# A change to a kernel

A Trainium2 kernel in Tile. Each change is traced through the code before it is run; then its result is given, and at the end why.

## The inputs

From the reference program:

~~~python
kernel_name = 'mk_sandwich_d1_jaxref_r4_36db59'
~~~

The reference program's inputs, by name, type and shape:

~~~text
L0_attn_x: float32 [8, 512, 512]
L0_attn_W_dkv: float32 [512, 128]
L0_attn_b_dkv: float32 [128]
L0_attn_W_dq: float32 [512, 128]
L0_attn_b_dq: float32 [128]
L0_attn_W_uk: float32 [128, 0]
L0_attn_b_uk: float32 [0]
L0_attn_W_uv: float32 [128, 512]
L0_attn_b_uv: float32 [512]
L0_attn_W_uq: float32 [128, 0]
L0_attn_b_uq: float32 [0]
L0_attn_W_qr: float32 [128, 512]
L0_attn_b_qr: float32 [512]
L0_attn_W_kr: float32 [512, 512]
L0_attn_b_kr: float32 [512]
L0_attn_W_o: float32 [512, 512]
L0_attn_b_o: float32 [512]
L0_ffn_SU_ug: float32 [512]
L0_ffn_SU_dp: float32 [2048]
L0_ffn_Wscale_ug: float32 [4096]
L0_ffn_Wscale_dp: float32 [512]
L0_ffn_W_up: float32 [2048, 512]
L0_ffn_W_gate: float32 [2048, 512]
L0_ffn_W_down: float32 [512, 2048]
~~~

## The kernel

This version passes the check below. Parts that the changes do not touch are left out, as marked.

~~~python
import math
from contextlib import ExitStack
import concourse.bass as bass
import concourse.tile as tile
from concourse import mybir
from concourse.bass import ds, ts
from concourse.masks import make_identity
from concourse._compat import with_exitstack
F32 = mybir.dt.float32
BF16 = mybir.dt.bfloat16
I32 = mybir.dt.int32
AF = mybir.ActivationFunctionType
ALU = mybir.AluOpType
AX = mybir.AxisListType
P = 128
NB, S, D = 8, 512, 512
DH, GH = 32, 4
NK = D // P
NT = S // P
INTER = 2048
NI = INTER // P
EPS = 1e-5
QSCALE = 1.0 / math.sqrt(DH)
C_BDKV, C_BDQ, C_BKR, C_BQR = 0, 1, 2, 6
# ... lines 25 to 45 left out
):
    nc = tc.nc
    PSUM = bass.MemoryType.PSUM
    const = ctx.enter_context(tc.tile_pool(name="const", bufs=1))
    stat = ctx.enter_context(tc.tile_pool(name="stat", bufs=12))
    dram = ctx.enter_context(tc.tile_pool(name="x1", bufs=1, space=bass.MemoryType.DRAM))
    x1d = [dram.tile([S, D], F32, name=f"x1d{b}", tag=f"x1d{b}") for b in range(NB)]
# ... lines 53 to 59 left out
    wsdp_bc = const.tile([P, D], F32, name="wsdp_bc")
    su = const.tile([P, NK, 1], F32, name="su")
    wsu = const.tile([P, NI], F32, name="wsu")
    bqs = const.tile([P, NK], F32, name="bqs")
    def scales():
        nc.vector.tensor_scalar_mul(bqs, pv[:, C_BQR : C_BQR + NK], QSCALE)
        nc.vector.tensor_scalar_mul(su[:, :, 0], pv[:, C_SU : C_SU + NK], 1.0 / math.sqrt(D))
# ... lines 67 to 70 left out
    qkv = ctx.enter_context(tc.tile_pool(name="a_qkv", bufs=2))
    xpool = ctx.enter_context(tc.tile_pool(name="a_x", bufs=1))
    xt_p = ctx.enter_context(tc.tile_pool(name="a_xt", bufs=2))
    def bn(dst, src, name):
        st = stat.tile([P, 6], F32, tag="st", name=f"st_{name}")
        nc.vector.bn_stats(out=st, in_=src)
        nc.vector.bn_aggr(out=dst, in_=st)
# ... lines 78 to 91 left out
    NP = NB // 2
# ... lines 93 to 97 left out
    wdd = dram.tile([P, NI * D], F32, name="wdd", tag="wdd")
    def room_of(u, name):
        pool, tag = (xpool, "x") if u % 3 == 0 else (xt_p, "xT")
        return pool.tile([P, NT, D], F32, tag=tag, name=name).rearrange("p t d -> p (t d)")
    def load_unit(p, i, what):
        t = room_of(units.index((p, i, what)), f"w_{p}_{i}_{what}")
        w = t.rearrange("p (s k m) -> p s k m", k=2, m=P)
        wt[p, i, what] = w
        for h in range(2):
            nc.sync.dma_start(
                out=w[:, 2 * h : 2 * h + 2].rearrange("p s k m -> p (s k) m"),
                in_=wsrc[what][:, ts(i + h * NH, P)].rearrange("(k p) m -> p k m", p=P),
# ... lines 110 to 116 left out
    rows = [(b, t) for b in range(NB) for t in range(NT)]
    room = {}
    xrow, xflat, xb = {}, {}, {}
    def in_load(j):
        b, t = rows[j]
        xrow[j] = room["xin"](f"xin_{b}_{t}")
        nc.sync.dma_start(out=xrow[j], in_=x1d[b][ts(t, P), :])
# ... lines 124 to 127 left out
    def in_shift(j):
        xr_, mv, rs = xrow[j]
        xrow[j] = xr_, rs, shift_of(mv, rs, 1, f"f{j}")
    def in_norm(j):
        xr_, rs, sh = xrow[j]
        nc.scalar.activation(xr_, xr_, AF.Identity, bias=sh[:, 0:1], scale=rs[:, 0:1])
        xrow[j] = xr_
    def in_step(j, had, n):
        if had:
            in_had(j)
            if j + 2 < n:
                in_shift(j + 2)
            return
        in_flip(j)
        if j + 3 < n:
            in_load(j + 3)
        if j + 1 < n:
            in_norm(j + 1)
        if j + 2 < n:
            in_stats(j + 2)
    def in_flip(j):
        ps = room["bank"](f"fxt_{j}").rearrange("p (k q) -> p k q", k=NK)
        for k in range(NK):
            nc.tensor.transpose(ps[:, k, :], xrow[j][:, ts(k, P)], ident)
        xflat[j] = room["flat"](f"xflat_{j}")
        nc.vector.tensor_mul(xflat[j], ps, su.to_broadcast([P, NK, P]))
    def in_had(j):
        b, t = rows[j]
        if t == 0:
            if b < 4:
                xb[b] = qkv.tile([P, NK, S], F32, tag=("kT", "qT")[b % 2], name=f"xb_{b}")
            else:
                xb[b] = home[b - 4] if b < 6 else xb[b - 6]
        ps = room["bank"](f"fxh_{j}").rearrange("p (k q) -> p k q", k=NK)
        nc.tensor.matmul(ps, lhsT=h128, rhs=xflat[j], start=True, stop=True)
# ... lines 163 to 169 left out
        d = xb[b][:, :, ts(t, P)]
# ... lines 171 to 173 left out
    def operand(p, k):
# ... lines 175 to 179 left out
        if p == 0 and k < 2:
            home.append(qkv.tile([P, NT, D], F32, tag="v", name=f"T{k + 1}"))
        if p == 0:
            o[f"T{k + 1}"] = home[k % 2][:, 2 * (k // 2) : 2 * (k // 2) + 2]
        else:
            b, half = [(0, 0), (0, 1), (1, 1), (1, 0)][k]
            o[f"T{k + 1}"] = xb[2 * p - 2 + b][:, 2 * half : 2 * half + 2]
        a, b = [(b12, b11), (b22, o.get("T1")), (b22, b12), (b21, o.get("T2"))][k]
        nc.vector.tensor_sub(o[f"T{k + 1}"], a, b)
    with ExitStack() as actx:
        wa = actx.enter_context(tc.tile_pool(name="wa", bufs=1))
        row = actx.enter_context(tc.tile_pool(name="a_row", bufs=4))
        cproj = actx.enter_context(tc.tile_pool(name="a_c", bufs=1))
        rp = actx.enter_context(tc.tile_pool(name="a_rope", bufs=3))
        pp = actx.enter_context(tc.tile_pool(name="a_p", bufs=1))
        fo = actx.enter_context(tc.tile_pool(name="a_fold", bufs=1))
        op = actx.enter_context(tc.tile_pool(name="a_o", bufs=2))
        sm = actx.enter_context(tc.tile_pool(name="a_sm", bufs=2))
        ps_s = actx.enter_context(tc.tile_pool(name="ps_s", bufs=3, space=PSUM))
        ps_o = actx.enter_context(tc.tile_pool(name="ps_o", bufs=1, space=PSUM))
        ps_f = actx.enter_context(tc.tile_pool(name="ps_f", bufs=1, space=PSUM))
        rdram = actx.enter_context(
            tc.tile_pool(name="rd", bufs=2, space=bass.MemoryType.DRAM)
        )
        actx.enter_context(tc.manual_schedule())
        xs, xr = {}, {}
        def load_x(b, by=1):
            xs[b] = xpool.tile([P, NT, D], F32, tag="x", name=f"x{b}")
            xv = x[b].rearrange("(c p) d -> p c d", p=P)
            for c in range(0, NT, by):
                nc.sync.dma_start(out=xs[b][:, c : c + by, :], in_=xv[:, c : c + by, :])
        def load_row(b, t):
            if b < NB - 1:
                xr[b, t] = row.tile([P, D], F32, tag="xr", name=f"xr_{b}_{t}", bufs=2)
            else:
                xr[b, t] = fo.tile(
                    [P, D], F32, tag="wwza"[t], name=f"xr_{b}_{t}", bufs=2 - t // 2
                )
            nc.sync.dma_start(out=xr[b, t], in_=x[b, ts(t, P), :])
        nc.vector.memset(wsdp_bc, 1.0)
        busy = ps_f.tile([P, S], F32, tag="f", name="busy")
        def keep_busy(n):
            for _ in range(n):
                nc.tensor.matmul(
                    busy[:, 0:P], lhsT=wsdp_bc[:, 0:P], rhs=wsdp_bc[:, P : 2 * P], start=True, stop=True
                )
        load_x(0)
        keep_busy(11)
        wdkv_sb = wa.tile([P, NK, P], F32, name="wdkv_sb")
        wdq_sb = wa.tile([P, NK, P], F32, name="wdq_sb")
        wkr_sb = wa.tile([P, NK, D], F32, name="wkr_sb")
        wuv_sb = wa.tile([P, D], F32, name="wuv_sb")
        wqr_sb = wa.tile([P, D], F32, name="wqr_sb")
        wo_sb = wa.tile([P, NK, D], F32, name="wo_sb")
        cs = wa.tile([P, 2, S], F32, name="cs")
        nc.sync.dma_start(out=wkr_sb, in_=wkr.rearrange("(k p) m -> p k m", p=P))
        nc.sync.dma_start(out=wdq_sb, in_=wdq.rearrange("(k p) m -> p k m", p=P))
        nc.sync.dma_start(out=wqr_sb, in_=wqr)
        nc.sync.dma_start(out=cs, in_=rope)
        ident_b = wa.tile([P, P], BF16, name="ident_b")
        ones_b = wa.tile([P, P], BF16, name="ones_b")
        ones_f = wa.tile([P, DH], F32, name="ones_f")
        bo3 = wa.tile([P, D], BF16, name="bo3")
        parts = []
        for i in range(2):
            parts.append(wa.tile([P, NT, GH, DH], BF16, name=f"parts{i}"))
        swap = [(i + DH // 2) % DH for i in range(DH)]
        xn, xT, cT, qT, kT, vv = {}, {}, {}, {}, {}, {}
        end = []
        def bank(wide, name):
            if wide or end:
                return ps_s.tile([P, 2, S], F32, tag="s", name=name)[:, 0, :]
            return ps_f.tile([P, S], F32, tag="f", name=name)
        made, small = [], []
        def out_bias_in():
            lin = row.tile([P, S], F32, tag="y", name="bo_in")
            nc.sync.dma_start(out=lin, in_=b_o.partition_broadcast(P))
# ... lines 257 to 262 left out
            made.append((lin, rep, repv))
        def out_bias():
            lin, rep, repv = made.pop()
            ps = bank(False, "ps_bo")
            for k in range(NK):
                nc.tensor.matmul(
                    ps, lhsT=repv[:, k, :], rhs=wo_sb[:, k, :], start=(k == 0), stop=(k == NK - 1)
                )
            nc.scalar.copy(rep, ps)
            small.append(lambda: nc.vector.tensor_add(lin, rep, lin))
            hi = row.tile([P, S], F32, tag="y", name="bo_hi")
            def upper_row():
                nc.vector.tensor_single_scalar(
                    hi.bitcast(I32), lin.bitcast(I32), -65536, op=ALU.bitwise_and
                )
            def keep(src, r):
                if r == 0:
                    nc.vector.tensor_scalar_mul(bo3, src, ident[:, 0:1])
                else:
                    nc.vector.scalar_tensor_tensor(
                        bo3, src, ident[:, r : r + 1], bo3, ALU.mult, ALU.add
                    )
            for r in range(2):
                small.append(upper_row)
                small.append(lambda r=r: keep(hi, r))
                small.append(lambda: nc.vector.tensor_sub(lin, lin, hi))
            small.append(lambda: keep(lin, 2))
        stats = {}
        def x_stats(b, t):
            if t == 0:
                stats[b] = stat.tile([P, NT, 2], F32, tag="mvx", name=f"mvx_{b}")
            bn(stats[b][:, t, :], xs[b][:, t, :], f"x{b}_{t}")
            if t == NT - 1:
                stats[b] = stats[b], inverse_std(stats[b], NT, f"x{b}")
# ... lines 297 to 299 left out
        def x_norm(b, t):
            rs, sh = stats[b]
            xn[b, t] = row.tile([P, D], F32, tag="xn", name=f"xn_{b}_{t}", bufs=3)
            nc.scalar.activation(
                xn[b, t], xs[b][:, t, :], AF.Identity, bias=sh[:, t : t + 1], scale=rs[:, t : t + 1]
            )
        def x_flip(b, t, wide=False):
            if t == 0:
                xT[b] = xt_p.tile([P, NK, S], F32, tag="xT", name=f"xT_{b}")
            ps = bank(wide, f"xt_{b}_{t}").rearrange("p (k q) -> p k q", k=NK)
            for k in range(NK):
                nc.tensor.transpose(ps[:, k, :], xn[b, t][:, ts(k, P)], ident)
            def leave():
                nc.scalar.copy(xT[b][:, :, ts(t, P)], ps)
            if wide:
                return leave
            leave()
        def compress(b, what, wide=False):
            w, col = {"ckv": (wdkv_sb, C_BDKV), "cq": (wdq_sb, C_BDQ)}[what]
            ps = bank(wide, f"ps_{what}_{b}")
            for k in range(NK):
                nc.tensor.matmul(
                    ps, lhsT=w[:, k, :], rhs=xT[b][:, k, :], start=(k == 0), stop=(k == NK - 1)
                )
            c = cproj.tile([P, S], F32, tag=what, name=f"{what}_{b}")
            nc.scalar.activation(c, ps, AF.Identity, bias=pv[:, col : col + 1])
            cT[b, what] = c
        def rotate(dst, ps, bias, scale, name, first=None, second=None):
            lin = rp.tile([P, S], F32, tag="lin", name=f"lin_{name}")
            nc.scalar.activation(lin, ps, AF.Identity, bias=bias, scale=scale)
            rotation(dst, lin, name, first, second)
        def rotation(dst, lin, name, first=None, second=None):
            def rest():
                rot = rp.tile([P, S], F32, tag="rot", name=f"rot_{name}", bufs=2)
                nc.vector.stream_shuffle(rot, lin, swap)
                (first or nc.gpsimd).tensor_mul(lin, lin, cs[:, 0, :])
                (second or nc.gpsimd).tensor_mul(rot, rot, cs[:, 1, :])
# ... lines 337 to 345 stand in the diff
            ps = bank(wide, f"ps_k_{b}_{g}")
            for k in range(NK):
                nc.tensor.matmul(
                    ps,
                    lhsT=wkr_sb[:, k, ts(g, P)],
                    rhs=xT[b][:, k, :],
                    start=(k == 0),
                    stop=(k == NK - 1),
                )
            rotate(
                kT[b][:, g, :], ps, pv[:, C_BKR + g : C_BKR + g + 1], 1.0, f"k{b}_{g}",
            )
        def query(b, g, wide=False):
            if g == 0:
                qT[b] = qkv.tile([P, NK, S], F32, tag="qT", name=f"qT_{b}")
            ps = bank(wide, f"ps_q_{b}_{g}")
            nc.tensor.matmul(
                ps, lhsT=wqr_sb[:, ts(g, P)], rhs=cT[b, "cq"], start=True, stop=True
            )
            rotate(
                qT[b][:, g, :], ps, bqs[:, g : g + 1], QSCALE, f"q{b}_{g}",
                *([nc.vector] * 2 if wide and b == g == 0 else []),
            )
        def value(b, t, wide=False):
            if t == 0:
                vv[b] = qkv.tile([P, NT, D], F32, tag="v", name=f"v_{b}")
            ps = bank(wide, f"ps_v_{b}_{t}")
            nc.tensor.matmul(
                ps, lhsT=cT[b, "ckv"][:, ts(t, P)], rhs=wuv_sb, start=True, stop=True
            )
            nc.scalar.copy(vv[b][:, t, :], ps)
        NF = D // 16
        folds = []
        def fold_load(n):
            w = fo.tile([P, NI, NF], F32, tag="w", name=f"fw_{n}", bufs=2)
            nc.sync.dma_start(
                out=w, in_=w_downT[:, ts(n, NF)].rearrange("(c p) m -> p c m", p=P)
            )
            folds.append((n, w))
        def fold(wide=False):
            n, w = folds.pop(0)
            ps = bank(wide, f"fd_{n}").rearrange("p (c m) -> p c m", c=NI)
            nc.tensor.matmul(ps, lhsT=h128, rhs=w, start=True, stop=True)
            z = fo.tile([P, NI, NF], F32, tag="z", name=f"fz_{n}")
            nc.scalar.copy(z, ps)
            fold_levels(n, w, z)
        def fold_levels(n, w, z):
            a = fo.tile([P, NI, NF], F32, tag="a", name=f"fa_{n}")
            def level(src, dst, h):
                sv = src.rearrange("p (a t b) n -> p a t (b n)", t=2, b=h)
                dv = dst.rearrange("p (a t b) n -> p a t (b n)", t=2, b=h)
                nc.vector.tensor_add(dv[:, :, 0, :], sv[:, :, 0, :], sv[:, :, 1, :])
                nc.vector.tensor_sub(dv[:, :, 1, :], sv[:, :, 0, :], sv[:, :, 1, :])
            def keep():
                nc.sync.dma_start(
                    out=wdd.rearrange("p (c m) -> p c m", c=NI)[:, :, ts(n, NF)], in_=w
                )
            levels.extend(
                [
                    lambda: level(z, a, 1),
                    lambda: level(a, z, 2),
                    lambda: level(z, a, 4),
                    lambda: level(a, w, 8),
                    keep,
                ]
            )
        levels = []
        HC = S // 2
        split_in_two = {}
        def half(h, ps, fn, b, what):
            cols = ts(h, HC)
            if fn is fold:
                n, w = folds[0]
                if h == 0:
                    split_in_two["z"] = fo.tile([P, NI, NF], F32, tag="z", name=f"fz_{n}")
                z = split_in_two["z"]
                blocks = ts(h, NI // 2)
                pv_ = ps.rearrange("p (c m) -> p c m", m=NF)
                nc.tensor.matmul(pv_, lhsT=h128, rhs=w[:, blocks, :], start=True, stop=True)
                def leave():
                    nc.scalar.copy(z[:, blocks, :], pv_)
                    if h == 1:
                        folds.pop(0)
                        fold_levels(n, w, z)
                return leave
            if fn is value:
                if what == h == 0:
                    vv[b] = qkv.tile([P, NT, D], F32, tag="v", name=f"v_{b}")
                nc.tensor.matmul(
# ... lines 435 to 440 stand in the diff
                w, bias = wkr_sb[:, :, ts(what, P)], pv[:, C_BKR + what : C_BKR + what + 1]
                if h == 0:
                    split_in_two["k"] = rp.tile([P, S], F32, tag="lin", name=f"lin_k{b}_{what}")
                dst = split_in_two["k"]
            else:
                w, col = {"ckv": (wdkv_sb, C_BDKV), "cq": (wdq_sb, C_BDQ)}[what]
                bias = pv[:, col : col + 1]
                if h == 0:
                    cT[b, what] = cproj.tile([P, S], F32, tag=what, name=f"{what}_{b}")
                dst = cT[b, what]
            for k in range(NK):
                nc.tensor.matmul(
                    ps, lhsT=w[:, k, :], rhs=xT[b][:, k, cols], start=k == 0, stop=k == NK - 1
                )
            def leave():
                nc.scalar.activation(dst[:, cols], ps, AF.Identity, bias=bias)
                if fn is key and h == 1:
                    rotation(kT[b][:, what, :], dst, f"k{b}_{what}")
            return leave
        brow, nms, pt, o_ps, o_sb, rec = {}, {}, {}, {}, {}, {}
        NG = NB * NK
        def row_max(n, qc):
            b, g = divmod(n, NK)
            if qc == 0:
                nms[n] = sm.tile([P, NT, GH], F32, tag="nm", name=f"nm_{n}")
            sp = [
                ps_s.tile([P, 2, S], F32, tag="s", name=f"s_{n}_{qc}_{h}") for h in range(2)
            ]
            for j in range(GH):
                rows = slice(j * DH, (j + 1) * DH)
                nc.tensor.matmul(
                    sp[j // 2][:, j % 2, :],
                    lhsT=qT[b][rows, g, ts(qc, P)],
# ... lines 474 to 495 left out
        def scores_t(n, c):
# ... lines 497 to 509 left out
            for j in range(GH):
                rows = slice(j * DH, (j + 1) * DH)
                nc.tensor.matmul(
                    sp[j // 2][:, j % 2, :],
                    lhsT=kT[b][rows, g, ts(c, P)],
                    rhs=qT[b][rows, g, :],
# ... lines 516 to 518 left out
            def weight(h):
                pt[n, c, h] = pp.tile(
                    [P, 2, S], F32, tag=f"p{c % 2}{h}", name=f"p_{n}_{c}_{h}", bufs=3 - c % 2
# ... lines 522 to 577 left out
        def divide(n):
            b, g = divmod(n, NK)
            if g == 0:
                oT[b] = op.tile([P, NK, S], F32, tag="oT", name=f"oT_{b}", bufs=1)
            nc.vector.tensor_mul(oT[b][:, g, :], o_sb[n], rec[n])
        def out_part(ps, b, qc, k):
            if k == 0:
                nc.tensor.matmul(ps, lhsT=ones_b, rhs=bo3, start=True, stop=False)
            nc.tensor.matmul(
                ps,
                lhsT=oT[b][:, k, ts(qc, P)],
# ... lines 589 to 592 left out
        def out_copy(ps, b, qc):
            ys[b, qc] = row.tile([P, D], F32, tag="y", name=f"y_{b}_{qc}")
            nc.scalar.copy(ys[b, qc], ps)
        def out_proj(b, qc):
            ps = bank(False, f"ps_y_{b}_{qc}")
# ... lines 598 to 600 left out
        def out_stats(b, qc):
# ... lines 602 to 604 left out
            if b < NB - 1:
# ... lines 606 to 609 left out
        def residual(b, qc):
            y, rs, sh = ys.pop((b, qc))
            nc.scalar.activation(y, y, AF.Identity, bias=sh[:, 0:1], scale=rs[:, 0:1])
            nc.gpsimd.tensor_add(y, xr[b, qc], y)
            ys[b, qc] = y
        def store(b, qc):
            nc.sync.dma_start(out=x1d[b][ts(qc, P), :], in_=ys.pop((b, qc)))
# ... lines 617 to 622 left out
        for t in range(NT):
            mv0.append(stat.tile([P, NT, 2], F32, tag="mvx", name=f"mvx_0_{t}"))
            bn(mv0[t][:, 0, :], xs[0][:, t, :], f"x0_{t}")
            norm0.append(inverse_std(mv0[t], 1, f"x0_{t}"))
# ... lines 627 to 630 left out
        for t in range(NT):
            xn[0, t] = row.tile([P, D], F32, tag="xn", name=f"xn_0_{t}", bufs=3)
            rs, sh = norm0[t]
            nc.scalar.activation(
                xn[0, t], xs[0][:, t, :], AF.Identity, bias=sh[:, 0:1], scale=rs[:, 0:1]
# ... lines 636 to 638 left out
            leaves.append(x_flip(0, t, True))
# ... lines 640 to 642 left out
        load_x(1, NT)
# ... lines 644 to 651 left out
        nc.vector.tensor_copy(ident_b, ident)
        for m in parts:
            nc.vector.memset(m, 0.0)
        key(0, 0, True)
        turn()
        compress(0, "cq", True)
        for t in range(NT - 1):
            x_stats(1, t)
        query(0, 0, True)
        turn()
        x_stats(1, NT - 1)
        key(0, 1, True)
        query(0, 1, True)
        turn()
        row_max(0, 0)
        row_max(0, 1)
        compress(0, "ckv", True)
        x_shift(1)
        row_max(0, 2)
        value(0, 0)
        value(0, 1, True)
        row_max(0, 3)
        for t in range(3):
            x_norm(1, t)
        key(0, 2)
        split(0)
        turn()
        row_max(1, 0)
        bias_rows(0)
        query(0, 2)
# ... lines 682 to 753 stand in the diff
        room["flat"] = lambda name: rp.tile([P, S], F32, tag="lin", name=name).rearrange(
            "p (k q) -> p k q", k=NK
        )
        room["a"] = room["flat"]
        room["z"] = lambda name: rp.tile([P, S], F32, tag="rot", name=name, bufs=2).rearrange(
            "p (k q) -> p k q", k=NK
        )
        room["bank"] = lambda name: bank(False, name)
# ... lines 762 to 771 stand in the diff
            if b > 0 and i - 2 in OUT:
                out_shift(b - 1, OUT[i - 2])
# ... lines 774 to 785 stand in the diff
            if b == NB - 1 and i == NK * NT - AHEAD + 1:
                end.append(True)
            second = scores_t(n, c)
# ... lines 789 to 802 stand in the diff
                bias_rows(n + 1)
                second()
            if c == 1 and n < NG - 1 or c == 3 and n < NG - 2:
                add_up(n, c)
            if n > NG - NK:
                if c == 1:
# ... lines 809 to 816 stand in the diff
            if u < NG * NT:
                row_max(*divmod(u, NT))
# ... lines 819 to 833 stand in the diff
            if b == NB - 2 and i == 8:
                for j in range(3):
                    in_load(j)
            elif b == NB - 2 and i == 11:
                in_stats(0)
                in_stats(1)
            elif b == NB - 2 and i == 13:
                in_shift(0)
                in_shift(1)
            elif b == NB - 2 and i == 14:
                in_norm(0)
            elif b == NB - 1 and 2 <= i < 5:
                load_unit(*units[i - 2])
            elif b == NB - 1 and 12 <= i:
# ... lines 848 to 856 stand in the diff
        weighed(NG - 1)
        b = NB - 1
        last = [
            ps_s.tile([P, 2, S], F32, tag="s", name=f"ps_y_{b}_{h}") for h in range(2)
        ]
        last = [last[qc // 2][:, qc % 2, :] for qc in range(NT)]
        while levels:
            levels.pop(0)()
        in_had(6)
        for k in range(NK):
            if k == 1:
                in_flip(7)
            elif k == 2:
                in_had(7)
                divide(NG - 2)
                sums(NG - 1, APART[NG - 1])
                divide(NG - 1)
            for qc in range(NT):
                out_part(last[qc], b, qc, k)
        for k in range(4):
            operand(0, k)
        for qc in range(NT):
            out_copy(last[qc], b, qc)
            out_stats(b, qc)
        for qc in range(NT):
            out_shift(b, qc)
        for qc in range(NT):
            y, rs, sh = ys.pop((b, qc))
            nc.vector.tensor_scalar(y, y, rs[:, 0:1], sh[:, 0:1], ALU.mult, ALU.add)
            nc.gpsimd.tensor_add(y, xr[b, qc], y)
            nc.gpsimd.dma_start(out=x1d[b][ts(qc, P), :], in_=y)
    fctx = ctx.enter_context(ExitStack())
    fctx.enter_context(tc.manual_schedule())
    fw = fctx.enter_context(tc.tile_pool(name="fw", bufs=1, reuse_waits="tile"))
    fs = fctx.enter_context(tc.tile_pool(name="fs", bufs=1, reuse_waits="tile"))
    ps_y = fctx.enter_context(tc.tile_pool(name="ps_y", bufs=1, space=PSUM, reuse_waits="tile"))
    ps_u = fctx.enter_context(tc.tile_pool(name="ps_u", bufs=4, space=PSUM, reuse_waits="tile"))
    def ubank(name):
        return ps_u.tile([P, S], F32, tag="u", name=name)
    room["xin"] = lambda name: fw.tile([P, D], F32, tag="xin", name=name, bufs=3)
# ... lines 897 to 903 left out
    def tt_tile(name):
        return fs.tile([P, 7 * P], F32, tag="tt", name=name, bufs=8)
    def pr_tile(name):
        return fs.tile([P, 2, S], F32, tag="pr", name=name, bufs=6)
# ... lines 908 to 959 left out
    psy0 = [ps_y.tile([P, D], F32, tag=f"y{t}", name=f"psy_0_{t}") for t in range(NT)]
# ... lines 961 to 963 left out
    wd_order = [f for b in range(NB - 1) for f in order_of(b)]
    wds = []
    def wd_load():
        if len(wds) < len(wd_order):
            t = fw.tile([P, D], F32, tag="wd", name=f"wd_{len(wds)}", bufs=3)
            nc.sync.dma_start(out=t, in_=wdd[:, ts(wd_order[len(wds)], D)])
            wds.append(t)
    wd_last = []
    def wd_load_last():
        n = len(wd_last)
        if n % 4 == 0:
            pool, tag = [(qkv, "kT"), (qkv, "qT"), (xt_p, "xT"), (xt_p, "xT")][n // 4]
            wd_home.append(
                xb[2 + n // 4] if n < 8 else pool.tile([P, NT, D], F32, tag=tag, name=f"wdl_{n // 4}")
            )
        wd_last.append(wd_home[-1][:, n % 4])
        nc.sync.dma_start(out=wd_last[n], in_=wdd[:, ts(order_of(NB - 1)[n], D)])
# ... lines 981 to 984 left out
    room["bank"] = ubank
    def product(p, i, what, n):
        w, rhs = wt[p, i, what], ops[p][OPERAND[n]]
        ps = ubank(f"{what}{n}_{p}_{i}")
# ... lines 989 to 994 left out
    def deep(p, i, n, gate, up, copied, place):
# ... lines 996 to 1000 left out
        def small(m):
# ... lines 1002 to 1004 left out
        if not inner:
            inner.extend(
                fs.tile([P, 2, HS], F32, tag="sig", name=f"inner{k}", bufs=4) for k in range(4)
            )
        turn = stream.index((p, i, n)) % 3
        m1, u2, m5, u3 = inner[0][:, 0], inner[0][:, 1], inner[1 + turn][:, 0], inner[1 + turn][:, 1]
        nc.scalar.copy(m1, small(1))
        nc.vector.tensor_add(gate[:, :HS], small(2), m1)
        place(1)
        nc.vector.tensor_add(u2, small(6), m1)
        nc.scalar.copy(m5, small(5))
        copied()
        place(2)
        nc.vector.tensor_add(u3, small(7), u2)
        nc.gpsimd.tensor_add(up[:, HS:], u3, m5)
        nc.vector.tensor_add(gate[:, HS:], small(3), u2)
        nc.gpsimd.tensor_add(gate[:, HS:], gate[:, HS:], m5)
        place(3)
        nc.vector.tensor_add(up[:, :HS], small(4), u3)
    gs = {}
    waiting = {b: [] for b in range(NB)}
# ... lines 1026 to 1029 left out
    def scale(b, f, c, s):
# ... lines 1031 to 1033 left out
        waiting[b].append((f, g, home, now[0]))
    def activate(s, c, f):
        nc.scalar.activation(s, c, AF.Silu, scale=pv[:, C_WSG + f : C_WSG + f + 1])
    def seven(p, i, what, filler, middle, hook):
        def use(c, b, half):
            f = i + half * NH
            if what == "g":
                gs[b, f] = fs.tile([P, S], F32, tag="sig", name=f"s_{b}_{f}", bufs=4)
                activate(gs[b, f], c, f)
            else:
                scale(b, f, c, gs.pop((b, f)))
# ... lines 1045 to 1073 left out
    def down_parts():
        b = turn_of[0]
        if b == NB - 1 or not waiting[b] or waiting[b][0][3] >= now[0]:
            return []
        f, g, home, _ = waiting[b].pop(0)
# ... lines 1079 to 1083 left out
        def part(t):
            if len(ys_) == t:
                ys_.append(ps_y.tile([P, D], F32, tag=f"y{t}", name=f"psy_{b}_{t}"))
            nc.tensor.matmul(
                ys_[t], lhsT=g[:, ts(t, P)], rhs=w, start=n == 0, stop=n == NI - 1
# ... lines 1089 to 1091 left out
            if t == NT - 1:
                free.append(home)
# ... lines 1094 to 1102 left out
    def finish(b, t, ps):
        if t == 0:
            fy[b] = fs.tile([P, NT, D], F32, tag="fy", name=f"fy_{b}")
# ... lines 1106 to 1109 left out
        mv = stat.tile([P, NT, 2], F32, tag="mvo", name=f"mvo_{b}", bufs=2)
        r, sr = [], []
        def residuals(t):
            for t in (t, t + 1):
                r.append(fs.tile([P, D], F32, tag=f"xres{t % 2}", name=f"xres_{b}_{t}"))
                nc.sync.dma_start(out=r[t], in_=x1d[b][ts(t, P), :])
        def norms(t):
            bn(mv[:, t, :], y[:, t], f"o{b}_{t}")
            if t == NT - 1:
                sr.append(inverse_std(mv, NT, f"o{b}"))
                residuals(0)
        def shift():
            sr.append(shift_of(mv, sr[0], NT, f"o{b}"))
        def close(t):
            rs, sh = sr
            nc.scalar.activation(
                y[:, t], y[:, t], AF.Identity, bias=sh[:, t : t + 1], scale=rs[:, t : t + 1]
            )
            nc.gpsimd.tensor_add(y[:, t], r[t], y[:, t])
            nc.sync.dma_start(out=out[b, ts(t, P), :], in_=y[:, t])
            if t == 1:
                residuals(2)
        for t in range(NT):
            ends.append(("vector", lambda t=t: norms(t)))
        ends.append(("vector", shift))
        for t in range(NT):
            ends.append(("scalar", lambda t=t: close(t)))
    def proceed(by=None):
        if ends and by in (None, ends[0][0]):
# ... lines 1139 to 1145 left out
    def prepare(p, i, n, at):
# ... lines 1147 to 1164 left out
        for kind in todo.get((i, n, at), ()):
            make(q, *kind)
    def make(q, kind, *which):
        if kind == "ops":
            ops[q] = {"B11": xb[2 * q][:, 0:2], "B21": xb[2 * q][:, 2:4], "B22": xb[2 * q + 1][:, 2:4]}
        elif kind == "tt":
            n, *k = which
            for k in k or range(3):
                deep_operand(q, n, k)
        elif kind == "T":
            operand(q, *which)
        else:
            deep_last(q, *which)
# ... lines 1178 to 1180 left out
    def pair(p, i, inputs):
        bA, bB = 2 * p, 2 * p + 1
        before = dict(rest_of)
# ... lines 1184 to 1189 left out
        def end(c, b, f):
            scale(b, f, c[:, 1], c[:, 0])
        def copied(n):
            if n in (1, 2, 6) and before:
                silu(*before[{1: "c22", 2: "c12", 6: "c21"}[n]])
            elif n == 5:
                silu(pr[2], bA, i)
            elif n in (7, 4):
                proceed("scalar")
            for fn in after.pop((n, 0), ()):
                fn()
        def place(n, at):
            if at in PARTS[n]:
                part()
            key = n, at
            if late and key in ((1, 2), (2, 2), (2, 3)):
                late.pop(0)()
            elif before and key in ((2, 2), (6, 3), (5, 1)):
                end(*before[{2: "c22", 6: "c12", 5: "c21"}[n]])
            elif key in ((6, 1), (6, 2)) and i > 0:
                nc.vector.tensor_add(pr[2][:, at - 1], pr[2][:, at - 1], pr[1][:, at - 1])
            elif key == (7, 1):
                end(pr[2], bA, i)
            elif key in ((1, 2), (7, 2), (4, 2)):
                proceed("vector")
            for fn in after.pop(key, ()):
                fn()
            prepare(p, i, n, at)
        after = {}
# ... lines 1219 to 1231 left out
        for n in ORDER:
            now[0] += 1
            q = stream.index((p, i, n))
# ... lines 1235 to 1245 left out
            pr[n] = new.get(n, new[1])
            deep(
                p, i, n, pr[n][:, 0], pr[n][:, 1], lambda n=n: copied(n), lambda at, n=n: place(n, at)
# ... lines 1249 to 1251 left out
            elif n == 6:
                add(6, 6, 1)
            elif n == 5:
                add(5, 5, 6)
            elif n == 7:
                add(6, 6, 7)
                add(7, 7, 5)
            elif n == 3:
                add(3, 3, 5)
            elif n == 4:
# ... lines 1262 to 1265 left out
    first = 2 * NT
    for _ in range(3):
        wd_load()
    for u, (p, i, what) in enumerate(units):
# ... lines 1270 to 1283 left out
        def middle():
            while steps:
                in_step(*steps.pop(0))
# ... lines 1287 to 1289 left out
        def hook(n):
            if sums and n != 1:
                sums.pop(0)()
            if u == 2 and n in (1, 2):
                in_stats(first + n - 1)
# ... lines 1295 to 1304 left out
            if n == 5 and len(steps) > 1:
                in_step(*steps.pop(0))
# ... lines 1307 to 1309 left out
        if u == 2:
            in_shift(first)
            in_shift(first + 1)
            in_norm(first)
        down()
    for p in range(1, NP):
        for i in range(NH):
            inputs = []
            if p + 1 < NP:
                for s in range(CUTS[i], CUTS[i + 1]):
                    inputs.append((2 * NT * (p + 1) + s // 2, s % 2, len(rows)))
# ... lines 1321 to 1324 left out
    for _ in range(8):
# ... lines 1326 to 1328 left out
    for k, (c, b, f) in rest_of.items():
        scale(b, f, c[:, 1], c[:, 0])
    b = NB - 1
    blocks = [g for _, g, _, _ in waiting[b]]
    assert order_of(b) == [f for f, _, _, _ in waiting[b]]
    def down_rows(ps, t, lo, hi):
        for n in range(lo, hi):
            nc.tensor.matmul(
                ps, lhsT=blocks[n][:, ts(t, P)], rhs=wd_last[n], start=n == 0, stop=n == NI - 1
            )
    def end_rows(ps, t, eng):
# ... lines 1340 to 1345 left out
        nc.scalar.activation(y, y, AF.Identity, bias=sh[:, 0:1], scale=rs[:, 0:1])
        eng.tensor_add(y, rest[t], y)
        nc.sync.dma_start(out=out[b, ts(t, P), :], in_=y)
# ... lines 1349 to 1351 left out
    ps = ubank("psz_0")
# ... lines 1353 to 1359 left out
    for t in range(NT):
        rest.append(fs.tile([P, D], F32, tag="sig", name=f"xres_{b}_{t}", bufs=4))
        nc.sync.dma_start(out=rest[t], in_=x1d[b][ts(t, P), :])
# ... lines 1363 to 1367 left out
        ps = following
# ... lines 1369 to 1384 left out
def kernel(**inputs):
# ... lines 1386 to 1389 left out
    at = lambda n: a["L0_attn_" + n]
    ff = lambda n: a["L0_ffn_" + n]
    packed = [at("b_dkv"), at("b_dq"), at("b_kr"), at("b_qr"), ff("SU_ug"), ff("SU_dp"), ff("Wscale_ug"), at("b_uv")]
    given = {
        "x": at("x"),
        "wdkv": at("W_dkv"),
        "wdq": at("W_dq"),
        "wkr": at("W_kr"),
        "wuv": at("W_uv"),
        "wqr": at("W_qr"),
        "wo": at("W_o"),
        "b_o": at("b_o"),
# ... lines 1402 to 1411 left out
    for name, v in given.items():
        v = np.ascontiguousarray(v)
        arrays[f"in_{name}"] = v
        args.append(
            nc.dram_tensor(f"in_{name}", v.shape, mybir.dt.from_np(v.dtype), kind="ExternalInput").ap()
        )
    args.append(nc.dram_tensor("out_0", (NB, S, D), F32, kind="ExternalOutput").ap())
# ... lines 1419 to 1422 left out
~~~

## The check

Each version is built for the chip and then run in the instruction-level simulator with its race detector on. The run must end, and the outputs must be finite and agree with the reference within bounds. A version can fail by a data race, a semaphore race, a deadlock, NaN or inf, wrong values, a read of memory that it has not written, or a refusal by the build. The simulator fills memory that was never written with NaN and refuses most reads of bytes that still belong to an earlier tile. Tile gives a tile its slot at its first write; tiles of one tag take their slots in the order in which the code first writes them, while other ready work may be reordered; a deadlock over slots is found when the kernel is built.

## Change 1, to the kernel above

~~~diff
--- before.py
+++ after.py
@@ -337,9 +337,11 @@
                 (first or nc.gpsimd).tensor_add(dst, lin, rot)
             turns.append(rest)
         turns = []
-        def turn():
+        def turn(one=False):
             while turns:
                 turns.pop(0)()
+                if one:
+                    return
         def key(b, g, wide=False):
             if g == 0:
                 kT[b] = qkv.tile([P, NK, S], F32, tag="kT", name=f"kT_{b}")
@@ -435,6 +437,22 @@
                     ps, lhsT=cT[b, "ckv"][:, ts(what, P)], rhs=wuv_sb[:, cols], start=True, stop=True
                 )
                 return lambda: nc.scalar.copy(vv[b][:, what, cols], ps)
+            if fn is query:
+                if what == h == 0:
+                    qT[b] = qkv.tile([P, NK, S], F32, tag="qT", name=f"qT_{b}")
+                if h == 0:
+                    split_in_two["q"] = rp.tile([P, S], F32, tag="lin", name=f"lin_q{b}_{what}")
+                dst = split_in_two["q"]
+                nc.tensor.matmul(
+                    ps, lhsT=wqr_sb[:, ts(what, P)], rhs=cT[b, "cq"][:, cols], start=True, stop=True
+                )
+                def leave():
+                    nc.scalar.activation(
+                        dst[:, cols], ps, AF.Identity, bias=bqs[:, what : what + 1], scale=QSCALE
+                    )
+                    if h == 1:
+                        rotation(qT[b][:, what, :], dst, f"q{b}_{what}")
+                return leave
             if fn is key:
                 if what == h == 0:
                     kT[b] = qkv.tile([P, NK, S], F32, tag="kT", name=f"kT_{b}")
@@ -682,72 +700,75 @@
         turn()
         row_max(1, 1)
         x_flip(1, 0)
-        BETWEEN = {
-            0: (x_flip, 1, 2), 1: (x_flip, 1, 3), 7: (query, 1, 0), 8: (query, 1, 1),
-            9: (query, 1, 2), 10: (query, 1, 3), 12: (x_flip, 2, 0), 13: (x_flip, 2, 1),
-        }
-        BEHIND = {7: (out_proj, -1, 0), 8: (out_proj, -1, 1), 9: (out_proj, -1, 2), 10: (out_proj, -1, 3)}
-        HALVES = {
-            15: ((value, 1, 1), (key, 1, 3)), 1: ((value, 0, 2), (compress, 1, "cq")),
-            3: ((value, 0, 3), (key, 1, 0)), 5: ((fold, 0, None), (key, 1, 1)),
-            11: ((fold, 0, None), (compress, 1, "ckv")), 13: ((value, 1, 0), (key, 1, 2)),
-        }
-        FIRST_BETWEEN = {
-            0: (x_flip, 1, 1), 1: (x_flip, 1, 2), 4: (x_flip, 1, 3), 9: (query, 1, 1),
-            10: (query, 1, 3), 12: (x_flip, 2, 0), 13: (x_flip, 2, 1),
-        }
-        FIRST_BEHIND = {
-            0: (value, 0, 2), 1: (key, 0, 3), 2: (query, 0, 3), 3: (value, 0, 3),
-            5: (compress, 1, "cq"), 6: (key, 1, 0), 7: (query, 1, 0), 9: (key, 1, 1),
-            11: (query, 1, 2), 12: (compress, 1, "ckv"),
-        }
+        plan = {}
+        def put(b, i, place, *work):
+            if len(work) == 1 or work[1] < NB:
+                plan.setdefault((NK * NT * b + i, place), []).append(work)
+        def both(b, i, small_, large):
+            large = large if large[1] < NB else None
+            small_ = small_ if len(small_) == 1 or small_[1] < NB else None
+            if large and small_:
+                for h in range(2):
+                    put(b, i + h, "behind", halves, 0, h, small_, large)
+            elif small_:
+                put(b, i, "behind", *small_)
+        def halves(_, h, small_, large):
+            ps = bank(False, f"ps_{large[0].__name__}_{large[1]}_{large[2]}_{h}")
+            both_ = [(*small_, None, None)[:3], large]
+            for leave in [half(h, ps[:, ts(n, HC)], *which) for n, which in enumerate(both_)]:
+                leave()
+        both(0, 0, (value, 0, 2), (key, 0, 3))
+        put(0, 2, "behind", query, 0, 3)
+        put(0, 3, "behind", value, 0, 3)
+        both(0, 4, (fold,), (compress, 1, "cq"))
+        both(0, 6, (query, 1, 0), (key, 1, 0))
+        put(0, 8, "behind", out_bias)
+        both(0, 9, (query, 1, 1), (key, 1, 1))
+        put(0, 11, "beside", query, 1, 2)
+        put(0, 11, "behind", compress, 1, "ckv")
+        both(0, 12, (value, 1, 0), (key, 1, 2))
+        put(0, 14, "beside", query, 1, 3)
+        put(0, 14, "behind", key, 1, 3)
+        for t in range(3):
+            put(0, 15 + t, "beside", value, 1, t + 1)
+        both(0, 15, (fold,), (compress, 2, "cq"))
+        for t, i in enumerate((0, 1, 4)):
+            put(0, i, "between", x_flip, 1, t + 1)
+        for t, i in enumerate((9, 12, 13, 16)):
+            put(0, i, "between", x_flip, 2, t)
+        for b in range(1, NB):
+            both(b, 1, (query, b + 1, 0), (key, b + 1, 0))
+            both(b, 3, (query, b + 1, 1), (compress, b + 1, "ckv"))
+            if b < NB - 1:
+                both(b, 5, (fold,), (key, b + 1, 1))
+            for t in range(NT):
+                put(b, 7 + t, "beside", value, b + 1, t)
+                put(b, 7 + t, "behind", out_proj, b - 1, t)
+            both(b, 11, (query, b + 1, 2), (key, b + 1, 2))
+            both(b, 13, (query, b + 1, 3), (key, b + 1, 3))
+            if b < NB - 1:
+                both(b, 15, (fold,), (compress, b + 2, "cq"))
+            for t, i in enumerate((8, 9, 12, 13)):
+                put(b, i, "between", x_flip, b + 2, t)
+        put(NB - 1, 3, "behind", fold)
+        put(NB - 1, 8, "beside", fold)
         OUT = {7: 0, 8: 1, 9: 2, 10: 3}
         APART = {n: (0, 2) for n in range(NG - NK, NG - 2)}
         APART[NG - 2], APART[NG - 1] = (0, 2, 3), (0, 1, 2, 3)
-        FOLDS = [4, 10, 15, NK * NT * (NB - 1) + 2]
-        READ = [0, 7, 12]
-        READ += [NK * NT * b + i for b in range(1, NB - 1) for i in (2, 8)]
-        READ.append(NK * NT * (NB - 1) - 1)
-        TWO = (7, 8, 9, 10, 15)
-        def halves(b, i):
-            for first, h in ((i, 0), ((i - 1) % (NK * NT), 1)):
-                if first not in HALVES or b == 0 and i < 13:
-                    continue
-                small_, large = HALVES[first]
-                d = -1 if first > i else 0
-                live = [
-                    (fn, b + n + d, what)
-                    for fn, n, what in (small_, large)
-                    if (b < NB - 1 if fn is fold else b + n + d < NB)
-                ]
-                if not live:
-                    return
-                if len(live) == 1:
-                    fn, *which = live[0]
-                    if h == 0:
-                        fn(*which)
-                    return
-                ps = bank(False, f"ps_{live[1][0].__name__}_{live[1][1]}_{live[1][2]}_{h}")
-                for leave in [half(h, ps[:, ts(n, HC)], *which) for n, which in enumerate(live)]:
-                    leave()
-        def piece(table, b, i, wide=False):
-            if b == 0 and table is BEHIND and i == 8:
-                out_bias()
-            pieces = table if b else FIRST_BETWEEN if table is BETWEEN else FIRST_BEHIND
-            if i in pieces:
-                fn, d, what = pieces[i]
-                if 0 <= b + d < NB:
-                    fn(b + d, what, *([True] if wide else []))
-            if table is BEHIND:
-                halves(b, i)
-            at = NK * NT * b + i
-            if at in FOLDS and (table is BETWEEN) == (i == 15 or b == NB - 1):
-                fold(wide)
-            if b == NB - 1 and (i, table is BEHIND) in ENTRY:
-                in_step(*ENTRY[i, table is BEHIND], 2 * NT)
+        READ = [1]
+        for b in range(NB - 1):
+            READ += [NK * NT * b + 12, NK * NT * (b + 1) + 2]
+        READ[-1] = NK * NT * (NB - 1)
+        READ.append(NK * NT * (NB - 1) + 4)
+        def piece(place, b, i):
+            for fn, *which in plan.get((NK * NT * b + i, place), ()):
+                fn(*which, *([True] if place == "beside" else []))
+            entry = i, {"between": False, "behind": True}.get(place)
+            if b == NB - 1 and entry in ENTRY:
+                in_step(*ENTRY[entry], 2 * NT)
         places = [
-            (0, False), (4, False), (4, True), (5, True), (6, True), (8, False), (10, False),
-            (11, True), (12, False), (12, True), (13, True), (14, True), (15, True),
+            (0, False), (1, True), (2, True), (4, False), (4, True), (5, True), (6, True),
+            (8, False), (11, True), (12, True), (13, True), (14, True), (15, True),
         ]
         ENTRY = {place: divmod(s, 2) for s, place in enumerate(places)}
         room["xin"] = lambda name: row.tile([P, D], F32, tag="xn", name=name, bufs=3)
@@ -762,10 +783,12 @@
         def early(b, i):
             if b > 0 and i - 3 in OUT:
                 residual(b - 1, OUT[i - 3])
-            if b + 2 < NB and i in (11, 12, 14):
-                x_norm(b + 2, (11, 12, 14).index(i))
-            if i == 0 and 0 < b + 1 < NB:
-                x_norm(b + 1, 3)
+            if b + 2 < NB and i in NORMS[b > 0]:
+                x_norm(b + 2, NORMS[b > 0].index(i))
+            if b == i == 0:
+                x_norm(1, 3)
+        NORMS = [(8, 11, 12, 14), (7, 8, 9, 11)]
+        STATS = [(3, 4, 5, 6), (1, 2, 3, 5)]
         def later(b, i):
             if b > 0 and i - 1 in OUT:
                 out_stats(b - 1, OUT[i - 1])
@@ -774,12 +797,14 @@
             if b > 0 and i - 5 in OUT:
                 store(b - 1, OUT[i - 5])
             if b + 2 < NB:
-                if i == 4:
-                    load_x(b + 2, NT)
-                elif 6 <= i < 10:
-                    x_stats(b + 2, i - 6)
-                elif i == 10:
+                if b == 0 and i == 1:
+                    load_x(2, NT)
+                elif i in STATS[b > 0]:
+                    x_stats(b + 2, STATS[b > 0].index(i))
+                elif i == STATS[b > 0][-1] + 1:
                     x_shift(b + 2)
+                elif i == 14 and b + 3 < NB:
+                    load_x(b + 3, NT)
         for t in range(NG * NT):
             n, c = divmod(t, NT)
             b, i = divmod(t, NK * NT)
@@ -789,14 +814,14 @@
             ends_group = c == NT - 1 and n + 1 < NG
             if not ends_group:
                 second()
-            turn()
+            turn(True)
             if c == 0 and n > 1:
                 invert(n - 2)
             if c == 3 and n > 1:
                 divide(n - 2)
             last_steps = t + AHEAD >= NG * NT
             if last_steps:
-                piece(BETWEEN, b, i)
+                piece("between", b, i)
             if t > 0:
                 weigh(*divmod(t - 1, NT))
             if ends_group:
@@ -809,8 +834,8 @@
                     sums(n - 1, APART[n - 1])
             elif c == 2 and n > 0:
                 sums(n - 1)
-            if not last_steps and (i not in TWO or b == NB - 1):
-                piece(BETWEEN, b, i)
+            if not last_steps:
+                piece("between", b, i)
             if c == 0 and n > 0:
                 weighed(n - 1)
             u = t + AHEAD
@@ -819,15 +844,17 @@
                 if u % NT == NT - 1:
                     split(u // NT)
             early(b, i)
-            turn()
+            turn(True)
             if c == 0 and 0 < n <= NG - NK:
                 add_pairs(n - 1)
             later(b, i)
             if b == 0 and i == 6:
                 out_bias_in()
-            if levels and (c > 0 or 0 < i and b < 1):
+            busy_dve = False
+            if levels and (c > 0 or b == NB - 1):
+                busy_dve = len(levels) % 5 != 1
                 levels.pop(0)()
-            if small:
+            if small and not busy_dve:
                 small.pop(0)()
             if t in READ:
                 fold_load(READ.index(t))
@@ -848,9 +875,8 @@
                 load_row(b, i - 12)
             elif b == NB - 1 and i in (8, 10):
                 combine(*units[i // 2 - 4][1:])
-            if i in TWO and b < NB - 1:
-                piece(BETWEEN, b, i, True)
-            piece(BEHIND, b, i)
+            piece("beside", b, i)
+            piece("behind", b, i)
             if n == NG - 1 and c == 2:
                 invert(NG - 2)
         weigh(NG - 1, NT - 1)
~~~

### Trace

1. The diff, in order.
 - `turn(one)`: runs one pending rotation instead of all; touches `rp` tags "lin" (3) and "rot" (2).
 - `half` gains `query`: tags "qT" and "lin", half of a "f" PSUM bank.
 - The tables become `plan`, `put`, `both`, `halves`; new step numbers for every projection, fold, `x_flip` and `out_proj`.
 - `READ`: new steps for `fold_load` (tag "w", bufs 2).
 - `places`: the entry steps move.
 - `early`/`later`: new steps for `x_norm`, `x_stats`, `load_x` (tags "xn" 3, "x" 1).
 - Loop: `turn(True)` twice a step; the `levels` condition becomes `c > 0 or b == NB - 1`; `small` is held back by `busy_dve`; `piece("beside")` and `piece("behind")` close the step.

2. Does one rotation per `turn(True)` fall behind? Two calls a step retire two. The most that one step adds is two: `both(b, 11, (query..2), (key..2))` adds both at i=12, and i=13 runs both before `both(b, 13, ...)` takes two "lin" tiles at its end. With 3 slots this holds. `both(0, 6, ...)` adds two at 7, retired at 8; the next pair starts at 9.

3. Are the q and k rows ready for `row_max`? Before the loop rows up to `row_max(1, 1)` are done, so AHEAD is 6 and step t makes row u = t+6. Batch 0 group 3 is u=12, t=6: key in 0 and 1, query at 2. Batch 1 group 0 is t=10: pieces at 6 and 7, rotated at 8. Group 1 is t=14: 9 and 10, rotated at 11. Group 2 is t=18: query at 11, key at 12 and 13. Group 3 is t=22: both at 14. Later batches use 1-2, 3-4, 5-6, 11-14, all earlier than their needs.

4. `half` for `query`: its one matmul has `start=True, stop=True` and is issued before the larger operand's chain on the other columns of the bank. PSUM rule 2 of the Trainium skill says that a start clears the bank's written-bits and not its data. The small product is complete, and only the large chain accumulates afterwards. Its `leave` reads PSUM on ScalarE and writes SBUF with `bqs`, written by `scales`. Legal.

5. Single-buffer tags. "cq": `compress(1)` at 4-5 follows `query(0, 3)` at 2; `compress(2)` at 15-16 follows `query(1, 3)` at 14; generally 15 follows 13-14. "ckv": `compress(2)` at steps 19-20 follows `value(1, 3)` at 17. The values of batch 1 come at 12, 15, 16, 17, and `weigh(4, 1)` is issued at 18. `xT[2]` columns 256:512 are read at 16 "behind", after `x_flip(2, 3)` at 16 "between". `x`: `load_x(3)` at 14 comes after `x_norm(2, 3)` in the same step's `early`; for later b the norms end at 11. "xn": norms at 7, 8, 9, 11 against flips 8, 9, 12, 13 hold at most three live tiles. All close.

6. Bias rows: `small` holds 1+6+1 = 8 items after step 8. Fold 0's levels run at 6, 7, 9, 10, 11; `busy_dve` is true at 9 and 10. Pops come at 11 to 16 (six), 20, and 22, where `keep` alone is left and `len(levels) % 5` is 1. `bo3` is finished at 22; `out_proj(0, 0)` is at 23. In time by one step.

7. Entries: thirteen places alternate flip and had for j = 0..6, ending with flip 6 at 15; `in_had(6)` follows the loop. `xb[0]` is taken at step 113, after step 111 of batch 6. Consistent.

8. Fold counts. `READ` has 1+14+1 = 16 entries: 1, 12, 18, 28, 34, ..., 98, 108, 112, 116. Folds come at 4, 15, 21, 31, 37, ..., 101, 111, then 115 from `put(NB - 1, 3, "behind", fold)` and 120 from `put(NB - 1, 8, "beside", fold)`: also 16, each after its load.

9. Are the "w" slots returned in time? Each w lives until its `keep`, the fifth item of `levels`. Early: fold 1 ends at step 16, pops at 17, 18, 19, 21, 22; `fold_load(3)` at 28 is later. Fold 12 ends at 102, pops at 103, 105, 106, 107, 109; load 14 at 112 is later.

10. The tail, one pop per step since b is 7. Fold 13 (added at the end of 111): four levels at 112-115, `keep` at 116, popped before `fold_load(15)` in that step. Fold 14 (added at the end of 115): levels 117-120, `keep` at 121. Fold 15 (added at the end of 120, after that step's pop): levels 122, 123, 124, 125, `keep` at 126.

11. Who takes "w" next? `load_row` for b = NB-1 uses `tag="wwza"[t]`, `bufs=2 - t // 2`, under `elif b == NB - 1 and 12 <= i` with `load_row(b, i - 12)`. Step 124: t=0, tag "w", gets fold 14's slot, whose keep was at 121. Step 125: t=1, tag "w". The two slots then hold `xr_7_0`, read only after the loop by `nc.gpsimd.tensor_add(y, xr[b, qc], y)`, and `fw_15`. The latter's last level is popped earlier in step 125, but its `keep` is popped at 126.

12. Can `keep` pass the load? Both are `nc.sync.dma_start` on the one SP queue, and the block is under `tc.manual_schedule()`, whose name and use say that the code's order is the schedule. The load of `xr_7_1` then needs the slot of `fw_15`; that slot is released by a DMA behind it on the same queue. Neither moves. The former schedule had its last fold at step 114, with pops at 114, 115, 117, 118, 119, five steps ahead of 124; the new one moved it to 120. The "z" row at 126 (last z read at 124) and the "a" row at 127 (last a read at 125) are fine, so the "w" row alone is one step early.

13. Weighing: the projections, PSUM halves and x buffers close. The tail of fold 15 against `load_row(7, 1)` is a circular wait over a slot, present on every schedule that keeps code order. A scheduler free to hoist `keep` would escape it, which leaves a small chance of passing. The forecast is a deadlock over slots, found when the kernel is built.

Verdict before the run: it deadlocks (chance of passing: 9 in 100).

### Result

The version deadlocked.

~~~text
DeadlockException: Deadlock detected!
Tile xr_7_1_7662 (needed by I-7663, InstDMACopy from kernel.py::218) is waiting for a slot of tag 'w' of pool 'a_fold' (bufs=2); all of that tag's slots are held by fw_15_7137, xr_7_0_7604.
If the tiles on a line above must be live at the same time, raise bufs= for their tag or give some of them another tag.
  line 1445, in kernel: with tile.TileContext(nc) as tc:
~~~

## Trying a fix

Steps 11 and 12 found this: `xr_7_1_7662` needs a slot of 'w' (bufs=2) while `fw_15_7137` awaits its `keep` and `xr_7_0_7604` stays live. A repair must make the second "w" row follow step 126; reordering "wwza" does so without moving folds or levels.

~~~diff
--- before.py
+++ after.py
@@ -214,5 +214,5 @@
             else:
                 xr[b, t] = fo.tile(
-                    [P, D], F32, tag="wwza"[t], name=f"xr_{b}_{t}", bufs=2 - t // 2
+                    [P, D], F32, tag="wzaw"[t], name=f"xr_{b}_{t}", bufs=(2, 1, 1, 2)[t]
                 )
             nc.sync.dma_start(out=xr[b, t], in_=x[b, ts(t, P), :])
~~~

Row 0 still takes fold 14's "w" at 124. Row 1 takes "z" at 125, last read at 124; row 2 takes "a" at 126, last read at 125; row 3 takes "w" at 127, after `keep` at 126. Slot counts and sizes stay the same. The new margins are one step each, but every release precedes its load in code. A later fault hidden behind the build's refusal remains possible, though a pass is likely. Chance of passing: 88 in 100.

The patched version passed the check.

The run confirms that the build now orders the program and that the check passes; the patched version was not run on a chip. The patch cures the fault for the check and gives up no part of the change, only slack. "must make the second "w" row follow step 126" is too strong: it need only follow `keep`, so a request later in step 126 also would, and a repair could instead issue `keep` ahead of the row load in step 125. No other printed place needs mending.

## Why change 1 failed

The `keep` of `fw_15` and the load of `xr_7_1` are both issued on the SP queue, and the message bears out that under `tc.manual_schedule()` this `keep`, which stands later in the code, was not moved ahead of the load that waits for its slot. The other slot went to `xr_7_0`, which is read only after the loop. Before the change the last fold's `keep` left two steps ahead of the first "w" row, so `"wwza"` found both slots due for release.

On a chip. The build stops while the instructions are being ordered, so no program exists and nothing reaches a chip.

The trace in hindsight. Steps 10 to 12 decided it, and the recount agrees with them on the `keep` and the load that conflict.

Step 12 is false in "with pops at 114, 115, 117, 118, 119, five steps ahead of 124". In the passing kernel steps 114 and 115 still pop the fold queued at 108. The last fold's items leave at 117, 118, 119, 121 and 122, so its `keep` is two steps ahead of 124.

Step 12 also took the meaning of `tc.manual_schedule()` from its name and use; the message bears it out for this `keep` and this load. AHEAD, in step 3, was inferred from the rows made before the loop.

Step 1 is false in "new step numbers for every projection, fold, `x_flip` and `out_proj`". `out_proj` stays at steps 7 to 10 of each batch from 1 on, and the flips of batch 1 stay at 0, 1 and 4. `query(0, 3)` and `value(0, 3)` stay at 2 and 3, and the fold paired with `key(b + 1, 1)` stays at 5 and 6 of batches 1 to 6. Nothing later in the trace rests on it.

To carry over. When a change moves the uses of a pool tag's tiles, or the requests for its slots, recount for each request, backlog included, that the last use of the tile whose slot it takes can come before it in the order that the schedule keeps.
